# A change to a kernel

A Trainium2 kernel in raw Bass. Each change is traced through the code before it is run; then its result is given, and at the end why.

## The inputs

From the reference program:

~~~python
kernel_name = 'mk_seq_postln_d4_jaxref_r8_d5fde8'
~~~

The reference program's inputs, by name, type and shape:

~~~text
L0_attn_x: float32 [16, 256, 128]
L0_attn_w_down_q: float32 [64, 128]
L0_attn_w_down_kv: float32 [64, 128]
L0_attn_w_up_q: float32 [1024, 64]
L0_attn_w_up_k: float32 [1024, 64]
L0_attn_w_up_v: float32 [1024, 64]
L0_attn_w_out: float32 [128, 1024]
L0_attn_ln_scale: float32 [128]
L0_attn_ln_bias: float32 [128]
L0_ffn_norm_scale: float32 [128]
L0_ffn_w_router: float32 [8, 128]
L0_ffn_w_up: float32 [8, 512, 128]
L0_ffn_w_down: float32 [8, 128, 256]
L1_attn_Wq: float32 [128, 128]
L1_attn_bq: float32 [128]
L1_attn_Wk: float32 [128, 128]
L1_attn_bk: float32 [128]
L1_attn_Wv: float32 [128, 128]
L1_attn_bv: float32 [128]
L1_attn_Wo: float32 [128, 128]
L1_attn_bo: float32 [128]
L1_ffn_centroids: float32 [8, 128]
L1_ffn_routing_bias: float32 [8]
L1_ffn_Wfc_r: float32 [8, 512, 128]
L1_ffn_Wproj_r: float32 [8, 128, 512]
L1_ffn_Wfc_sh: float32 [2, 512, 128]
L1_ffn_Wproj_sh: float32 [2, 128, 512]
L2_attn_Wq: float32 [128, 128]
L2_attn_Wk: float32 [128, 128]
L2_attn_Wv: float32 [128, 128]
L2_attn_Wo: float32 [128, 128]
L2_attn_Wg: float32 [16, 128]
L2_attn_bg: float32 [16]
L2_ffn_router_w: float32 [128, 8]
L2_ffn_router_b: float32 [8]
L2_ffn_w1: float32 [8, 128, 128]
L2_ffn_b1: float32 [8, 128]
L2_ffn_w2: float32 [8, 128, 128]
L2_ffn_b2: float32 [8, 128]
L3_attn_Wq: float32 [128, 128]
L3_attn_bq: float32 [128]
L3_attn_Wk: float32 [128, 128]
L3_attn_bk: float32 [128]
L3_attn_Wv: float32 [128, 128]
L3_attn_bv: float32 [128]
L3_attn_Wa: float32 [16, 128]
L3_attn_ba: float32 [16]
L3_attn_Wb: float32 [16, 128]
L3_attn_bb: float32 [16]
L3_attn_conv_q: float32 [128, 1, 4]
L3_attn_conv_k: float32 [128, 1, 4]
L3_attn_conv_v: float32 [128, 1, 4]
L3_attn_Wo: float32 [128, 128]
L3_attn_bo: float32 [128]
L3_ffn_gate_W: float32 [128, 8]
L3_ffn_W1: float32 [8, 128, 64]
L3_ffn_b1: float32 [8, 64]
L3_ffn_W2: float32 [8, 64, 128]
L3_ffn_b2: float32 [8, 128]
L3_ffn_Ws1: float32 [128, 64]
L3_ffn_bs1: float32 [64]
L3_ffn_Ws2: float32 [64, 128]
L3_ffn_bs2: float32 [128]
L3_ffn_route_scale: float32 []
~~~

## The kernel

This version passes the check below. Parts that the changes do not touch are left out, as marked.

~~~python
from contextlib import ExitStack
import concourse.bass as bass
from concourse import mybir
from concourse.alu_op_type import AluOpType as ALU
F32 = mybir.dt.float32
F16 = mybir.dt.float16
U32 = mybir.dt.uint32
ACT = mybir.ActivationFunctionType
AX_X = mybir.AxisListType.X
P = 128
D = 128
SEQS, SEQ = 16, 256
TOK = SEQS * SEQ
BLK = 512
TPB = BLK // P
NBLK = TOK // BLK
SPB = BLK // SEQ
E = 8
HEADS0, DH0, RANK0 = 16, 64, 64
PAIRS = HEADS0 // 2
UNITS = PAIRS * 2 * SPB
DH = 8
CH0 = 4
CH1 = 4
NSH = 2
CAP = max(int(TOK * 1.25 / E), 4)
STEPS = 8
CPT = 2
TURNS = SEQ // (STEPS * CPT)
NSTEP = STEPS * CPT
LN_EPS = 1e-5
FILL = (0,4,4,4)
LNFILL = 0
RMS_EPS = 1e-6
L2_EPS = 1e-6
NEG = -1.0e30
VPER1, VPER2, VPER3, VPER4 = 280, 52, 48, 45
PPER1, PPER2, PPER4 = 7, 2, 2
class Count:
    def __init__(self, sem, per=1):
        self.sem, self.per = sem, per
    def at(self, turn, n=0):
        return turn * self.per + (n + 1)
class Steps:
    def __init__(self, eng, sem, turn, per):
        self.eng, self.sem, self.turn, self.per, self.n = eng, sem, turn, per, 0
    def do(self, instruction):
        instruction.then_inc(self.sem, 1)
        self.n += 1
    def sync(self):
        self.eng.wait_ge(self.sem, self.turn * self.per + self.n)
    def end(self):
        assert self.n == self.per, (self.n, self.per)
def build(nc, t, out):
    with ExitStack() as ctx:
        def sb(name, shape, dt=F32):
            return ctx.enter_context(nc.sbuf_tensor(name, shape, dt))
        def sem(name):
            return ctx.enter_context(nc.semaphore(name))
        ident = sb("ident", [P, P])
        rope_sin = sb("rope_sin", [P, SEQ])
        head_ones = sb("head_ones", [P, P])
        iota8 = sb("iota8", [P, E])
        sel_pair = sb("sel_pair", [E, E // 2, P])
        cols = sb("cols", [P, 24])
        wd0 = sb("wd0", [P, P])
        big1 = sb("big1", [P, CPT * STEPS * SEQS * (DH + 1)])
        wup0 = big1[:, 0:HEADS0 * DH0]
        vo0 = big1[:, HEADS0 * DH0:2 * HEADS0 * DH0].rearrange("p (a m) -> p a m", a=PAIRS)
        rope_cos = big1[:, 2 * HEADS0 * DH0:2 * HEADS0 * DH0 + SEQ]
        gated_keys = [big1[:, h * STEPS * SEQS * (DH + 1):(h + 1) * STEPS * SEQS * (DH + 1)]
                      .rearrange("p (t b e) -> p t b e", t=STEPS, b=SEQS) for h in range(CPT)]
        wr0 = sb("wr0", [P, E])
        big0 = sb("big0", [P, 5 * TOK])
        def parts(o, e, c):
            both = big0[:, o:o + e * c * P].bitcast(F16)
            return [both[:, n * e * c * P:(n + 1) * e * c * P].rearrange("p (e c m) -> p e c m", e=e, c=c)
                    for n in range(2)]
        up0 = parts(0, E, CH0)
        o = E * CH0 * P
        dn0 = parts(o, E, 2)
        o += E * 2 * P
        NE1 = E + NSH
        up1 = parts(o, NE1, CH1)
        o += NE1 * CH1 * P
        dn1 = parts(o, NE1, CH1)
        o += NE1 * CH1 * P
        up0_raw = big0[:, o:o + E * CH0 * P]
        dn0_raw = big0[:, o:o + E * 2 * P]
        assert o + E * CH0 * P <= 5 * TOK
        hist = [big0[:, n * TOK:(n + 1) * TOK] for n in range(5)]
        w1a = sb("w1a", [P, 4, P])
        bo1 = sb("bo1", [P, P])
        wr1 = sb("wr1", [P, E])
        rb1 = sb("rb1", [P, E])
        w2a = sb("w2a", [P, 2, P])
        wv2 = sb("wv2", [P, DH, P])
        wg2 = sb("wg2", [P, P])
        wo2 = sb("wo2", [P, DH, P])
        wr2 = sb("wr2", [P, E])
        rb2 = sb("rb2", [P, E])
        up2 = sb("up2", [P, E, P])
        dn2 = sb("dn2", [P, E, P])
        b1_2 = sb("b1_2", [P, E])
        b2_2 = sb("b2_2", [E, P])
        w3a = sb("w3a", [P, 3, P])
        wab3 = sb("wab3", [P, 2, P])
        conv3 = sb("conv3", [P, 3, 4])
        wo3 = sb("wo3", [P, DH, P])
        wr3 = sb("wr3", [P, E])
        up3 = sb("up3", [P, E // 2, P])
        dn3 = sb("dn3", [P, E // 2, P])
        b1_3 = sb("b1_3", [P, E // 2])
        b2_3 = sb("b2_3", [E + 1, P])
        ws1_3 = sb("ws1_3", [P, 64])
        ws2_3 = sb("ws2_3", [64, P])
        sel_e = sb("sel_e", [P, DH, P])
        LNS, LNB, RMSW, BQ1, BK1, BV1, BG2, BQ3, BK3, BV3, BA3, BB3, BO3, BS3, RS3 = range(15)
        def col(n):
            return cols[:, n:n + 1]
        x_tok = sb("x_tok", [P, TPB, P])
        x_new = sb("x_new", [P, TPB, P])
        x_t = sb("x_t", [P, BLK])
        x_in = sb("x_in", [P, TPB, P])
        x_out = sb("x_out", [P, TPB, P])
        x_parts = x_out[:, :, :].rearrange("p t m -> p (t m)").bitcast(F16)
        x_h, x_l = x_parts[:, 0:BLK], x_parts[:, BLK:2 * BLK]
        keep = sb("keep", [P, TOK // P, P])
        gate2 = sb("gate2", [P, TOK // P, E])
        stats = sb("stats", [P, TPB, 6])
        mv = sb("mv", [P, TPB, 2])
        vare = sb("vare", [P, TPB])
        rstd = sb("rstd", [P, TPB])
        eps_ln = sb("eps_ln", [P, TPB])
        eps_rms = sb("eps_rms", [P, TPB])
        mhalf = sb("mhalf", [P, 8])
        phalf = sb("phalf", [P, 8])
        ones = sb("ones", [P, 1])
        gate_scratch = sb("gate_scratch", [P, 1])
        score = sb("score", [P, TPB, E])
        score_r = sb("score_r", [P, TPB, E])
        top8 = sb("top8", [P, TPB, E])
        top8i = sb("top8i", [P, TPB, E], U32)
        top8f = sb("top8f", [P, TPB, 2])
        oh = sb("oh", [P, 2, TPB, E])
        ohs = sb("ohs", [P, 2, TPB, E])
        two = sb("two", [P, 2, TPB])
        dif = sb("dif", [P, TPB])
        wts = sb("wts", [P, 2, TPB])
        gates = sb("gates", [P, TPB, E])
        wides = [sb(f"wide{n}", [P, 2 * BLK]) for n in range(8)]
        room = [wides[n // 2][:, (n % 2) * BLK:(n % 2 + 1) * BLK] for n in range(16)]
        up1_raw = wides[8 - NE1 // 2:]
        keep_f = keep[:, :, :].rearrange("p k m -> p (k m)")
        dn1_raw = [keep_f[:, n * 2 * CH1 * P:(n + 1) * 2 * CH1 * P] for n in range(E // 2)] + [wides[2][:, :]]
        assert len(dn1_raw) == NE1 // 2 and 8 - NE1 // 2 > 2
        ps = [ctx.enter_context(nc.psum_tensor(f"ps{n}", [P, BLK], F32)) for n in range(8)]
        def tiles(ap):
            return ap.rearrange("p (t m) -> p t m", t=TPB)
        def halves(ap):
            return ap.rearrange("p (s q) -> p s q", s=2)
        loaded_x = Count(sem("loaded_x"))
        w_small = sem("w_small")
        w_up = [sem(f"w_up{n}") for n in range(1 + (E + NSH) // 2)]
        w_dn = [sem(f"w_dn{n}") for n in range(1 + (E + NSH) // 2)]
        w_late = sem("w_late")
        consts = sem("consts")
        vo_mm = sem("vo_mm")
        vo_done = sem("vo_done")
        x_taken = Count(sem("x_taken"))
        high_done, split_done = sem("high_done"), sem("split_done")
        class Norms:
            def __init__(self, tag, calls, turned):
                self.var = Count(sem(tag + "_var"), calls)
                self.rstd = Count(sem(tag + "_rstd"), calls)
                self.x = Count(sem(tag + "_x"), calls)
                self.tr = Count(sem(tag + "_tr"), turned)
                self.xt = Count(sem(tag + "_xt"), turned)
        def norm_stats(dve, st, nm, i, c, src):
            for k in range(TPB):
                st.do(dve.bn_stats(stats[:, k, :], src[:, k, :]))
            st.sync()
            st.do(dve.memset(gate_scratch[:, :], 0.0))
            for k in range(TPB):
                last = dve.bn_aggr(mv[:, k, :], stats[:, k, :])
                if k < TPB - 1:
                    st.do(last)
                else:
                    last.then_inc(nm.var.sem, 1)
        def rms_stats(dve, st, nm, i, c, src, sq):
            for k in range(TPB):
                last = dve.tensor_tensor_reduce(out=sq[:, k, :], in0=src[:, k, :], in1=src[:, k, :],
                                                scale=1.0 / D, scalar=0.0, op0=ALU.mult, op1=ALU.add,
                                                accum_out=mv[:, k, 1:2])
                if k < TPB - 1:
                    st.do(last)
                else:
                    last.then_inc(nm.var.sem, 1)
        def norm_rstd(pool, st, nm, i, c, eps):
            pool.wait_ge(nm.var.sem, nm.var.at(i, c))
            st.do(pool.tensor_tensor(vare[:, :], mv[:, :, 1], eps[:, :], ALU.add))
            st.sync()
            pool.tensor_tensor(rstd[:, :], vare[:, :], mhalf[:, 0:TPB], ALU.pow).then_inc(nm.rstd.sem, 1)
        def norm_apply(dve, st, nm, i, c, src, dst, centre=True):
            dve.wait_ge(nm.var.sem, nm.var.at(i, c))
            dve.wait_ge(nm.rstd.sem, nm.rstd.at(i, c))
            for k in range(TPB):
                if centre:
                    last = dve.tensor_scalar(dst[:, k, :], src[:, k, :], mv[:, k, 0:1], rstd[:, k:k + 1],
                                             ALU.subtract, ALU.mult)
                else:
                    last = dve.tensor_scalar(dst[:, k, :], src[:, k, :], rstd[:, k:k + 1], None, ALU.mult)
                if k < TPB - 1:
                    st.do(last)
                else:
                    last.then_inc(nm.x.sem, 1)
            st.sync()
            dve.wait_ge(nm.x.sem, nm.x.at(i, c))
        def norm_transpose(pe, nm, i, c, r, src, bank):
            pe.wait_ge(nm.x.sem, nm.x.at(i, c))
            for k in range(TPB):
                last = pe.transpose(bank[:, k * P:(k + 1) * P], src[:, k, :], ident[:, :])
            last.then_inc(nm.tr.sem, 1)
        def norm_copy(act, nm, i, r, dst, bank, scale=None, bias=None):
            act.wait_ge(nm.tr.sem, nm.tr.at(i, r))
            if scale is None:
                last = act.activation(dst[:, :], bank[:, :], ACT.Copy)
            else:
                last = act.activation(dst[:, :], bank[:, :], ACT.Identity, scale=scale,
                                      bias=0.0 if bias is None else bias)
            last.then_inc(nm.xt.sem, 1)
        def raw_parts():
            flat = lambda v: v.rearrange("p e c m -> p (e c m)")
            yield w_up[0], up0_raw, flat(up0[0]), flat(up0[1])
            for raws, arrived, w in ((up1_raw, w_up[1:], up1), (dn1_raw, w_dn[1:], dn1)):
                for n, raw in enumerate(raws):
                    two_e = slice(2 * n, 2 * n + 2)
                    yield arrived[n], raw[:, :], flat(w[0][:, two_e]), flat(w[1][:, two_e])
            yield w_dn[0], dn0_raw, flat(dn0[0]), flat(dn0[1])
        RAWS = 2 + 2 * (NE1 // 2)
        def hidden_parts(n):
            both = room[n].bitcast(F16)
            return both[:, 0:BLK], both[:, BLK:2 * BLK]
        def split_down(pe, bank, n, w, first, last_chunk, high, low):
            h_h, h_l = hidden_parts(n)
            pe.wait_ge(*high)
            for k in range(TPB):
                for m in range(2):
                    pe.matmul(bank[:, k * P:(k + 1) * P], h_h[:, k * P:(k + 1) * P], w[m],
                              start=(first and k == 0 and m == 0), stop=False, skip_group_check=True)
            pe.wait_ge(*low)
            for k in range(TPB):
                last = pe.matmul(bank[:, k * P:(k + 1) * P], h_l[:, k * P:(k + 1) * P], w[0],
                                 start=False, stop=last_chunk, skip_group_check=True)
            return last
        def low_1_done(i, n):
            if n < CH1:
                return h1_first.sem, h1_first.at(i, n)
            return h1_l[n % 2].sem, h1_l[n % 2].at(i, (n - CH1) // 2)
        def low_1(eng, i, x, odd):
            for n in range(CH1 * x + odd, CH1 * (x + 1), 2) if x else range(CH1):
                eng.wait_ge(h1.sem, h1.at(i, n))
                high, low = hidden_parts(n % (2 * CH1))
                if n < CH1 * x + 2 and x >= 2:
                    eng.wait_ge(dn1_mm.sem, dn1_mm.at(i, x - 2))
                eng.tensor_tensor(low, room[8 + n % 4][:, :], high, ALU.subtract).then_inc(low_1_done(i, n)[0], 1)
        def high_x(act, i, c):
            act.wait_ge(n1.xt.sem, n1.xt.at(i, 1 if c == 0 else 3))
            act.activation(x_h[:, :], x_t[:, :], ACT.Copy).then_inc(xh.sem, 1)
        def low_x(dve, i, c):
            dve.wait_ge(xh.sem, xh.at(i, c))
            dve.tensor_tensor(x_l[:, :], x_t[:, :], x_h[:, :], ALU.subtract).then_inc(xl.sem, 1)
        def split_mm(pe, bank, w, e, c, i, call, first):
            if first:
                pe.wait_ge(xh.sem, xh.at(i, call))
            pe.matmul(bank[:, :], w[0][:, e, c, :], x_h[:, :], start=True, stop=False)
            pe.matmul(bank[:, :], w[1][:, e, c, :], x_h[:, :], start=False, stop=False)
            if first:
                pe.wait_ge(xl.sem, xl.at(i, call))
            return pe.matmul(bank[:, :], w[0][:, e, c, :], x_l[:, :], start=False, stop=True)
        def keep_warm(pe, bank, count):
            for _ in range(count):
                pe.matmul(bank[:, :], up0[0][:, 0, 0, :], up0[0][:, 0, :, :], start=True, stop=True)
        def router_mm(pe, src_t, w, bank, done):
            for k in range(TPB):
                last = pe.matmul(bank[:, k * E:(k + 1) * E], src_t[:, k * P:(k + 1) * P], w[:, :],
                                 start=True, stop=True)
            last.then_inc(done.sem, 1)
        def top_two(dve, st, src):
            st.sync()
            st.do(dve.memset(gate_scratch[:, :], 0.0))
            for k in range(TPB):
                st.do(dve.max(top8[:, k, :], src[:, k, :]))
            st.sync()
            st.do(dve.memset(gate_scratch[:, :], 0.0))
            for k in range(TPB):
                st.do(dve.max_index(top8i[:, k, :], top8[:, k, :], src[:, k, :]))
            st.sync()
            st.do(dve.tensor_copy(top8f[:, :, :], top8i[:, :, 0:2]))
            st.sync()
            for n in range(2):
                st.do(dve.tensor_tensor(oh[:, n, :, :], iota8[:, :].unsqueeze(1).to_broadcast([P, TPB, E]),
                                        top8f[:, :, n:n + 1].to_broadcast([P, TPB, E]), ALU.is_equal))
        def pick_two(dve, st, src):
            st.sync()
            for n in range(2):
                st.do(dve.tensor_tensor(ohs[:, n, :, :], oh[:, n, :, :], src[:, :, :], ALU.mult))
            st.sync()
            st.do(dve.tensor_reduce(two[:, :, :].rearrange("p n t -> p (n t)"),
                                    ohs[:, :, :, :].rearrange("p n t e -> p (n t) e"), AX_X, ALU.add))
        def soft_two(dve, st, first, second, done):
            st.sync()
            dve.tensor_tensor(dif[:, :], first, second, ALU.subtract).then_inc(done.sem, 1)
        def soft_act(act, i, dif_done, done):
            act.wait_ge(dif_done.sem, dif_done.at(i))
            act.activation(wts[:, 0, :], dif[:, :], ACT.Sigmoid)
            act.activation(wts[:, 1, :], dif[:, :], ACT.Sigmoid, scale=-1.0).then_inc(done.sem, 1)
        def gate_sum(dve, st, dst):
            for n in range(2):
                st.do(dve.tensor_tensor(ohs[:, n, :, :], oh[:, n, :, :],
                                        wts[:, n, :].unsqueeze(2).to_broadcast([P, TPB, E]), ALU.mult))
            st.sync()
            st.do(dve.tensor_tensor(dst, ohs[:, 0, :, :], ohs[:, 1, :, :], ALU.add))
        def gated_add(dve, st, y, gate, src, dst):
            st.sync()
            for k in range(TPB):
                last = dve.scalar_tensor_tensor(out=dst[:, k, :], in0=y[:, k * P:(k + 1) * P],
                                                scalar=gate[:, k, :], in1=src[:, k, :],
                                                op0=ALU.mult, op1=ALU.add)
                if k < TPB - 1:
                    st.do(last)
            return last
        n1 = Norms("n1", 7, 6)
# ... lines 334 to 415 left out
        read = Count(sem("read"), NSTEP)
# ... lines 417 to 440 left out
        HS = SEQS // 2
# ... lines 442 to 446 left out
        def wide(n):
            return wides[n][:, :].rearrange("p (t b e) -> p t b e", t=STEPS, b=SEQS)
        block = ctx.enter_context(nc.Block())
        @block.sync
        def _(sp):
# ... lines 452 to 462 left out
            for name, raws, arrived in (("up1", up1_raw, w_up[1:]), ("dn1", dn1_raw, w_dn[1:])):
                for n, raw in enumerate(raws):
                    sp.dma_start(raw[:, :], t[name][:, 2 * n:2 * n + 2, :, :].rearrange("p e c m -> p (e c m)")
                                 ).then_inc(arrived[n], 16)
            sp.wait_ge(split_done, 1)
            sp.dma_start(dn0_raw, t["dn0"].rearrange("p e c m -> p (e c m)")).then_inc(w_dn[0], 16)
            for name, dst in (("up2", up2[:, :, :]), ("dn2", dn2[:, :, :]), ("b1_2", b1_2[:, :]),
# ... lines 470 to 549 left out
            def per_seq(n, t, g):
                v = hist[n].rearrange("p (b t) -> p b t", b=SEQS)[:, g * HS:(g + 1) * HS, bass.ds(t, 1)]
                return v.to_broadcast([P, HS, DH])
            def read_out(i, n):
                h, k = n // STEPS, n % STEPS
                for g in range(2):
                    last = pool.tensor_tensor(wide(4 + h)[:, k, g * HS:(g + 1) * HS, :],
                                              st3[g][(n + 1) % 2][:, :, 0:DH],
                                              per_seq(0, i * NSTEP + n, g), ALU.mult)
                last.then_inc(read.sem, 1)
            def delta_pool(i):
                for n in range(NSTEP):
                    for g in range(2):
                        pool.wait_ge(state[g].sem, i * NSTEP + (n + 1))
                        pool.tensor_tensor(decayed[g][:, :, :], st3[g][n % 2][:, :, 0:DH],
                                           per_seq(3, i * NSTEP + n, g), ALU.mult).then_inc(decay[g].sem, 1)
                    if n >= 1:
                        read_out(i, n - 1)
                for g in range(2):
                    pool.wait_ge(state[g].sem, i * NSTEP + (NSTEP + 1))
                read_out(i, NSTEP - 1)
# ... lines 571 to 579 left out
        def _(act):
# ... lines 581 to 585 left out
            for arrived, raw, high, low in raw_parts():
                act.wait_ge(arrived, 16)
                act.activation(high, raw, ACT.Copy).then_inc(high_done, 1)
            act.wait_ge(split_done, RAWS)
            with act.Fori(0, NBLK) as i:
                norm_copy(act, n1, i, 0, h_t, ps[6], scale=col(LNS), bias=col(LNB))
# ... lines 592 to 594 left out
                def copy_qk(p):
                    for w in range(2):
                        n = 2 * p + w
                        act.wait_ge(qk_mm.sem, qk_mm.at(i, n))
                        if n >= 2:
                            act.wait_ge(qk_rot.sem, qk_rot.at(i, n - 2))
                            act.wait_ge(qk_cos.sem, qk_cos.at(i, n - 2))
                        act.activation(qa[w][:, :], ps[w][:, :], ACT.Copy).then_inc(qk_cp.sem, 1)
# ... lines 603 to 659 left out
                def gelu_1(x):
                    for n in range(CH1 * x, CH1 * (x + 1)):
                        act.wait_ge(up1_mm.sem, up1_mm.at(i, n))
                        if x >= 2 and n % CH1 == 0:
                            act.wait_ge(dn1_mm.sem, dn1_mm.at(i, x - 2))
                        if n >= 4:
                            act.wait_ge(*low_1_done(i, n - 4))
                        act.activation(room[8 + n % 4][:, :], ps[n % 4][:, :], ACT.Gelu)
                        act.activation(hidden_parts(n % (2 * CH1))[0], ps[n % 4][:, :],
                                       ACT.Gelu).then_inc(h1.sem, 1)
                gelu_1(0)
                soft_act(act, i, d1, s1)
                for x in range(1, NE1):
                    gelu_1(x)
                norm_copy(act, n1, i, 4, x_t, ps[6])
                for w in range(2):
                    act.wait_ge(qk2_mm.sem, qk2_mm.at(i, w))
                    act.activation(room[3 + w][:, :], ps[w][:, :], ACT.Copy,
                                   scale=(float(DH) ** -0.5 if w == 0 else 1.0)).then_inc(qk2_cp.sem, 1)
                for w in range(2):
                    act.wait_ge(qk2_min.sem, qk2_min.at(i, w))
                    act.activation(room[5 + w][:, :], room[1 + w][:, :], ACT.Exp).then_inc(qk2_exp.sem, 1)
                act.wait_ge(qk2_mm.sem, qk2_mm.at(i, 2))
                act.activation(room[0][:, :], ps[2][:, :], ACT.Sigmoid, bias=col(BG2)).then_inc(qk2_cp.sem, 1)
                norm_copy(act, n1, i, 5, x_t, ps[6])
                soft_act(act, i, d2, s2)
            act.wait_ge(w_late, 16 * 17)
            with act.Fori(0, NBLK) as i:
                act.wait_ge(gt2_mm.sem, gt2_mm.at(i))
                act.activation(gt[0:E, :], ps[4][0:E, :], ACT.Copy).then_inc(gt2.sem, 1)
                for e in range(E):
                    act.wait_ge(xm2_mm.sem, xm2_mm.at(i, e))
                    if e >= 2:
                        act.wait_ge(up2_mm.sem, up2_mm.at(i, e - 2))
                    act.activation(room[2 + e % 2][:, :], ps[6 + e % 2][:, :], ACT.Copy).then_inc(xm2_cp.sem, 1)
                    act.wait_ge(up2_mm.sem, up2_mm.at(i, e))
                    if e >= 2:
                        act.wait_ge(dn2_mm.sem, dn2_mm.at(i, e - 2))
                    act.activation(room[4 + e % 2][:, :], ps[e % 2][:, :], ACT.Gelu,
                                   bias=b1_2[:, e:e + 1]).then_inc(h2.sem, 1)
                norm_copy(act, n2, i, 0, x_t, ps[6])
                for w, b in enumerate((BQ3, BK3, BV3)):
                    act.wait_ge(pre3_mm.sem, pre3_mm.at(i, w))
                    act.activation(padded[w][:, :, 2:2 + SEQ], halves(ps[w][:, :]), ACT.Silu,
                                   bias=col(b)).then_inc(pre3.sem, 1)
                for w in range(3):
                    act.wait_ge(conv.sem, conv.at(i, w))
                    act.activation(room[3 + w][:, :], room[6 + w][:, :], ACT.Silu).then_inc(csl.sem, 1)
                act.wait_ge(csl.sem, csl.at(i, 2))
                act.activation(room[6][:, :], room[3][:, :], ACT.Square)
                act.activation(room[7][:, :], room[4][:, :], ACT.Square).then_inc(sq3.sem, 1)
                for w, b in enumerate((BA3, BB3)):
                    act.wait_ge(pre3_mm.sem, pre3_mm.at(i, 3 + w))
                    act.activation(room[9 + w][:, :], ps[3 + w][:, :], ACT.Sigmoid,
                                   bias=col(b)).then_inc(pre3.sem, 1)
            def copy_rep(i, h):
                act.wait_ge(rep_mm.sem, rep_mm.at(i, h))
                for g in range(2):
                    for e in range(4):
                        for dst, bank in ((wide(h), ps[g]), (gated_keys[h], ps[2 + g])):
                            act.activation(dst[:, :, :, 4 * g + e],
                                           bank[:, e * P:(e + 1) * P].rearrange("p (b t) -> p t b", b=SEQS),
                                           ACT.Copy)
                bvv = hist[2].rearrange("p (b t) -> p t b", b=SEQS)
                act.activation(gated_keys[h][:, :, :, DH], bvv[:, bass.ds(i * NSTEP + h * STEPS, STEPS), :],
                               ACT.Copy).then_inc(rep_cp.sem, 1)
            def delta_act(i, last):
                for h in range(CPT):
                    if h == 0:
                        copy_rep(i, 1)
                    elif not last:
                        copy_rep(i + 1, 0)
                    act.wait_ge(o3_mm.sem, o3_mm.at(i, h))
                    o3v = hist[0].rearrange("p (b t) -> p b t", b=SEQS)
                    act.activation(o3v[:, :, bass.ds(i * NSTEP + h * STEPS, STEPS)],
                                   ps[4 + h][:, 0:STEPS * SEQS].rearrange("p (b t) -> p b t", b=SEQS),
                                   ACT.Identity, bias=col(BO3)).then_inc(o3.sem, 1)
            copy_rep(0, 0)
            with act.Fori(0, TURNS - 1) as i:
                delta_act(i, False)
            delta_act(TURNS - 1, True)
            with act.Fori(0, NBLK) as i:
                act.wait_ge(o3.sem, CPT * TURNS)
                act.activation(room[0][:, :], hist[0][:, bass.ds(i * BLK, BLK)], ACT.Copy).then_inc(o3_st.sem, 1)
                norm_copy(act, n4, i, 0, x_t, ps[6])
                act.wait_ge(sig3_in.sem, sig3_in.at(i))
                act.activation(score_r[:, :, :], score[:, :, :], ACT.Sigmoid).then_inc(sig3.sem, 1)
                for p in range(E // 2 + 1):
                    act.wait_ge(up3_mm.sem, up3_mm.at(i, p))
                    if p < E // 2:
                        act.activation(room[1 + p][:, :], ps[p % 2][:, :], ACT.Gelu,
                                       bias=b1_3[:, p:p + 1]).then_inc(h3.sem, 1)
                    else:
                        act.activation(room[1 + p][0:64, :], ps[p % 2][0:64, :], ACT.Gelu,
                                       bias=cols[0:64, BS3:BS3 + 1]).then_inc(h3.sem, 1)
                act.wait_ge(gt3_mm.sem, gt3_mm.at(i))
                act.activation(gt[0:E, :], ps[4][0:E, :], ACT.Copy).then_inc(gt3.sem, 1)
        @block.tensor
        def _(pe):
            pe.wait_ge(w_small, 16 * 22)
            for p in range(PAIRS):
                src = (room[1] if p < 4 else room[2])[:, (p % 4) * P:(p % 4 + 1) * P]
                for j in range(2):
                    rows = slice(j * 64, j * 64 + 64)
                    last = pe.matmul(ps[p // 4][rows, (p % 4) * P:(p % 4 + 1) * P],
                                     room[0][rows, p * RANK0:(p + 1) * RANK0], src[rows, :],
                                     start=True, stop=True)
            last.then_inc(vo_mm, 1)
            pe.wait_ge(vo_done, 2)
            with pe.Fori(0, NBLK) as i:
                norm_transpose(pe, n1, i, 0, 0, x_new, ps[6])
                pe.wait_ge(n1.xt.sem, n1.xt.at(i, 0))
                pe.matmul(ps[7][:, :], wd0[:, :], h_t[:, :], start=True, stop=True)
                for k in range(TPB):
                    last = pe.matmul(ps[5][:, k * RANK0:(k + 1) * RANK0], h_t[:, k * P:(k + 1) * P],
                                     wd0[:, RANK0:2 * RANK0], start=True, stop=True)
                last.then_inc(c_mm.sem, 1)
                pe.wait_ge(c_cp.sem, c_cp.at(i))
                def project(p):
                    for w in range(2):
                        rows = slice(w * 64, w * 64 + 64)
                        if p >= 1:
                            pe.wait_ge(qk_cp.sem, qk_cp.at(i, 2 * (p - 1) + w))
                        pe.matmul(ps[w][:, :], wup0[rows, p * P:(p + 1) * P], c_t[rows, :],
                                  start=True, stop=True).then_inc(qk_mm.sem, 1)
                project(0)
                for n in range(UNITS + 6):
                    if n < UNITS:
                        p, j, s = n // 4, (n // 2) % 2, n % 2
                        rows = slice(j * 64, j * 64 + 64)
                        pe.wait_ge(qk_rot.sem, qk_rot.at(i, 2 * p + 1))
                        if n >= 2:
                            pe.wait_ge(pr_exp.sem, pr_exp.at(i, n - 2))
                        q_r, k_r = rot[0][p % 2], rot[1][p % 2]
                        for q in range(2):
                            last = pe.matmul(ps[2 + n % 2][:, q * SEQ:(q + 1) * SEQ],
                                             q_r[rows, s * SEQ + q * P:s * SEQ + (q + 1) * P],
                                             k_r[rows, s * SEQ:(s + 1) * SEQ], start=True, stop=True)
                        last.then_inc(sc_mm.sem, 1)
                        if n % 4 == 0 and p + 1 < PAIRS:
                            project(p + 1)
                    if 0 <= n - 2 < UNITS:
                        m = n - 2
                        if m >= 2:
                            pe.wait_ge(pt_cp.sem, pt_cp.at(i, m - 2))
                        keep_warm(pe, ps[4 + m % 2], FILL[n % 4])
                        pe.wait_ge(pr_norm.sem, pr_norm.at(i, m))
                        for kt in range(2):
                            for q in range(2):
                                last = pe.transpose(ps[4 + m % 2][:, kt * SEQ + q * P:kt * SEQ + (q + 1) * P],
                                                    ex[m % 2][:, q * SEQ + kt * P:q * SEQ + (kt + 1) * P],
                                                    ident[:, :])
                        last.then_inc(pt_mm.sem, 1)
                    if 0 <= n - 3 < UNITS:
                        m = n - 3
                        p, j, s = m // 4, (m // 2) % 2, m % 2
                        pe.wait_ge(pt_cp.sem, pt_cp.at(i, m))
                        if m % 4 == 0 and p >= 1:
                            pe.wait_ge(ov_cp.sem, ov_cp.at(i, p - 1))
                        for kt in range(2):
                            last = pe.matmul(ps[6][j * 64:j * 64 + 64, s * SEQ:(s + 1) * SEQ],
                                             ck[:, (2 * s + kt) * RANK0:(2 * s + kt + 1) * RANK0],
                                             pts[m % 2][:, kt * SEQ:(kt + 1) * SEQ],
                                             start=(kt == 0), stop=(kt == 1))
                        last.then_inc(pv_mm.sem, 1)
                    if n >= 5 and (n - 5) % 4 == 3 and n - 5 < UNITS:
                        p = (n - 5) // 4
                        pe.wait_ge(ov_cp.sem, ov_cp.at(i, p))
                        for k in range(TPB):
                            last = pe.matmul(ps[7][:, k * P:(k + 1) * P], ovs[:, k * P:(k + 1) * P],
                                             vo0[:, p, :], start=(p == 0 and k == 0), stop=(p == PAIRS - 1),
                                             skip_group_check=True)
                        last.then_inc(y0_mm.sem, 1)
                norm_transpose(pe, n1, i, 2, 1, x_new, ps[6])
                pe.wait_ge(n1.xt.sem, n1.xt.at(i, 1))
                router_mm(pe, x_t, wr0, ps[7], r0_mm)
                pe.wait_ge(split_done, RAWS)
                def up_0(e):
                    for c in range(2):
                        n = 2 * e + c
                        if n >= 2:
                            pe.wait_ge(h0.sem, h0.at(i, n - 2))
                        for g in range(2):
                            last = split_mm(pe, ps[2 * c + g], up0, e, 2 * g + c, i, 0, n == 0 and g == 0)
                        last.then_inc(up0_mm.sem, 1)
                up_0(0)
                for e in range(E):
                    if e + 1 < E:
                        up_0(e + 1)
                    if e >= 2:
                        pe.wait_ge(acc0.sem, acc0.at(i, e - 2))
                    for c in range(2):
                        n = 2 * e + c
                        last = split_down(pe, ps[4 + e % 2], 2 + n % 4, [w[:, e, c, :] for w in dn0],
                                          c == 0, c == 1, (h0_h.sem, h0_h.at(i, n)), (h0_l.sem, h0_l.at(i, n)))
                    last.then_inc(dn0_mm.sem, 1)
                norm_transpose(pe, n1, i, 3, 2, x_tok, ps[6])
                pe.wait_ge(n1.xt.sem, n1.xt.at(i, 2))
                for w in range(3):
                    pe.matmul(ps[w][:, :], w1a[:, w, :], x_t[:, :], start=True, stop=True).then_inc(qkv1_mm.sem, 1)
                pe.wait_ge(qk1.sem, qk1.at(i))
                pe.matmul(ps[3][:, :], head_ones[:, :], room[0][:, :], start=True, stop=True).then_inc(co1_mm.sem, 1)
                pe.wait_ge(ov1.sem, ov1.at(i))
                for k in range(TPB):
                    last = pe.matmul(ps[4][:, k * P:(k + 1) * P], room[5][:, k * P:(k + 1) * P], w1a[:, 3, :],
                                     start=True, stop=True)
                last.then_inc(y1_mm.sem, 1)
                norm_transpose(pe, n1, i, 4, 3, x_tok, ps[6])
                pe.wait_ge(n1.xt.sem, n1.xt.at(i, 3))
                router_mm(pe, x_t, wr1, ps[7], r1_mm)
                def up_1(x):
                    for c in range(CH1):
                        n = CH1 * x + c
                        if n >= CH1:
                            pe.wait_ge(h1.sem, h1.at(i, n - CH1))
                        split_mm(pe, ps[n % 4], up1, x, c, i, 1, n == 0).then_inc(up1_mm.sem, 1)
                up_1(0)
                for x in range(NE1):
                    if x + 1 < NE1:
                        up_1(x + 1)
                    o = max(x - 1, 0)
                    if o >= 2 and x >= 2:
                        pe.wait_ge(acc1.sem, acc1.at(i, o - 2))
                    for c in range(CH1):
                        n = CH1 * x + c
                        last = split_down(pe, ps[4 + o % 2], n % (2 * CH1), [w[:, x, c, :] for w in dn1],
                                          c == 0 and x != 1, c == CH1 - 1,
                                          (h1.sem, h1.at(i, n)), low_1_done(i, n))
                    last.then_inc(dn1_mm.sem, 1)
                norm_transpose(pe, n1, i, 5, 4, x_tok, ps[6])
                pe.wait_ge(n1.xt.sem, n1.xt.at(i, 4))
                for w, wt in enumerate((w2a[:, 0, :], w2a[:, 1, :], wg2[:, :])):
                    pe.matmul(ps[w][:, :], wt, x_t[:, :], start=True, stop=True).then_inc(qk2_mm.sem, 1)
                def value_2(j):
                    if j >= 2:
                        pe.wait_ge(kv2.sem, kv2.at(i, j - 2))
                    pe.matmul(ps[3 + j % 2][:, :], wv2[:, j, :], x_t[:, :], start=True, stop=True).then_inc(v2_mm.sem, 1)
                value_2(0)
                value_2(1)
                for j in range(DH):
                    if j + 2 < DH:
                        value_2(j + 2)
                    pe.wait_ge(qs2.sem, qs2.at(i, j))
                    for k in range(TPB):
                        last = pe.matmul(ps[7][:, k * P:(k + 1) * P], room[9 + j % 2][:, k * P:(k + 1) * P],
                                         wo2[:, j, :], start=(j == 0 and k == 0), stop=(j == DH - 1),
                                         skip_group_check=True)
                    last.then_inc(y2_mm.sem, 1)
                norm_transpose(pe, n1, i, 6, 5, x_tok, ps[6])
                pe.wait_ge(n1.xt.sem, n1.xt.at(i, 5))
                router_mm(pe, x_t, wr2, ps[7], r2_mm)
            pe.wait_ge(s2_done, 1)
            for n in range(2):
                last = pe.matmul(ps[0][0:E, n:n + 1], load2[:, n, :], ones[:, :], start=True, stop=True)
            last.then_inc(fix_mm, 1)
            pe.wait_ge(w_late, 16 * 17)
            with pe.Fori(0, NBLK) as i:
                pe.wait_ge(taken2.sem, taken2.at(i))
                for k in range(TPB):
                    last = pe.transpose(ps[4][0:E, k * P:(k + 1) * P], gates[:, k, :], ident[:, :])
                last.then_inc(gt2_mm.sem, 1)
                pe.wait_ge(gt2.sem, gt2.at(i))
                for k in range(TPB):
                    last = pe.matmul(ps[5][:, k * P:(k + 1) * P], gt[0:E, k * P:(k + 1) * P], b2_2[:, :],
                                     start=True, stop=True)
                last.then_inc(bias2_mm.sem, 1)
                def turn_2(e):
                    pe.wait_ge(xm2.sem, xm2.at(i, e))
                    if e >= 2:
                        pe.wait_ge(xm2_cp.sem, xm2_cp.at(i, e - 2))
                    for k in range(TPB):
                        last = pe.transpose(ps[6 + e % 2][:, k * P:(k + 1) * P],
                                            room[e % 2][:, k * P:(k + 1) * P], ident[:, :])
                    last.then_inc(xm2_mm.sem, 1)
                turn_2(0)
                for e in range(E + 1):
                    if e + 1 < E:
                        turn_2(e + 1)
                    if e < E:
                        pe.wait_ge(xm2_cp.sem, xm2_cp.at(i, e))
                        if e >= 2:
                            pe.wait_ge(h2.sem, h2.at(i, e - 2))
                        pe.matmul(ps[e % 2][:, :], up2[:, e, :], room[2 + e % 2][:, :],
                                  start=True, stop=True).then_inc(up2_mm.sem, 1)
                    if e >= 1:
                        m = e - 1
                        pe.wait_ge(h2.sem, h2.at(i, m))
                        if m >= 2:
                            pe.wait_ge(acc2.sem, acc2.at(i, m - 2))
                        for k in range(TPB):
                            last = pe.matmul(ps[2 + m % 2][:, k * P:(k + 1) * P],
                                             room[4 + m % 2][:, k * P:(k + 1) * P], dn2[:, m, :],
                                             start=True, stop=True)
                        last.then_inc(dn2_mm.sem, 1)
                norm_transpose(pe, n2, i, 0, 0, x_tok, ps[6])
                pe.wait_ge(n2.xt.sem, n2.xt.at(i))
                for w in range(5):
                    wt = w3a[:, w, :] if w < 3 else wab3[:, w - 3, :]
                    pe.matmul(ps[w][:, :], wt, x_t[:, :], start=True, stop=True).then_inc(pre3_mm.sem, 1)
                pe.wait_ge(sq3.sem, sq3.at(i))
                for w in range(2):
                    for k in range(TPB):
                        last = pe.matmul(ps[5][:, w * TPB + k:w * TPB + k + 1],
                                         room[6 + w][:, k * P:(k + 1) * P], ones[:, :], start=True, stop=True)
                last.then_inc(ss3_mm.sem, 1)
                pe.wait_ge(rn3.sem, rn3.at(i))
                for w in range(2):
                    for k in range(TPB):
                        n = w * TPB + k
                        last = pe.matmul(ps[6 + w][:, k * P:(k + 1) * P], rn[:, n:n + 1].to_broadcast([P, P]),
                                         ident[:, :], start=True, stop=True)
                    last.then_inc(rb3_mm.sem, 1)
            def replicate(i, h, first):
                if first:
                    pe.wait_ge(taken3.sem, NBLK)
                else:
                    pe.wait_ge(rep_cp.sem, i * CPT + h)
                for n, src in enumerate((hist[1], hist[4])):
                    kv = src.rearrange("p (b t) -> p b t", b=SEQS)[:, :, bass.ds(i * NSTEP + h * STEPS, STEPS)]
                    for e in range(DH):
                        last = pe.matmul(ps[2 * n + e // 4][:, (e % 4) * P:(e % 4 + 1) * P], sel_e[:, e, :], kv,
                                         start=True, stop=True)
                last.then_inc(rep_mm.sem, 1)
            def project_3(i, h):
                pe.wait_ge(read.sem, read.at(i, STEPS * (h + 1) - 1))
                for e in range(DH):
                    last = pe.matmul(ps[4 + h][:, 0:STEPS * SEQS], wo3[:, e, :],
                                     wide(4 + h)[:, :, :, e].rearrange("p t b -> p b t"),
                                     start=(e == 0), stop=(e == DH - 1))
                last.then_inc(o3_mm.sem, 1)
            def delta_pe(i, last):
                replicate(i, 1, False)
                project_3(i, 0)
                if not last:
                    replicate(i + 1, 0, False)
                project_3(i, 1)
            replicate(0, 0, True)
            with pe.Fori(0, TURNS - 1) as i:
                delta_pe(i, False)
            delta_pe(TURNS - 1, True)
            with pe.Fori(0, NBLK) as i:
                pe.wait_ge(o3_st.sem, o3_st.at(i))
                for k in range(TPB):
                    last = pe.transpose(ps[6][:, k * P:(k + 1) * P], room[0][:, k * P:(k + 1) * P], ident[:, :])
                last.then_inc(o3_tr.sem, 1)
# ... lines 1005 to 1020 left out
                def gate_rows(p):
                    if p >= 2:
                        pe.wait_ge(hg3.sem, hg3.at(i, p - 2))
                    pe.matmul(ps[2 + p % 2][:, :], sel_pair[:, p, :], gt[0:E, :],
                              start=True, stop=True).then_inc(gb3_mm.sem, 1)
# ... lines 1026 to 1045 left out
        def _(dve):
# ... lines 1047 to 1049 left out
            for n, (_, raw, high, low) in enumerate(raw_parts()):
                dve.wait_ge(high_done, n + 1)
                dve.tensor_tensor(low, raw, high, ALU.subtract).then_inc(split_done, 1)
            dve.wait_ge(split_done, RAWS)
            x_tf, x_nf, x_if = (v[:, :, :].rearrange("p k m -> p (k m)") for v in (x_tok, x_new, x_in))
            with dve.Fori(0, NBLK) as i:
# ... lines 1056 to 1115 left out
                def gated_hidden(e):
                    for c in range(2):
                        n = 2 * e + c
                        dve.wait_ge(sl0.sem, sl0.at(i, n))
                        if n >= 4:
                            dve.wait_ge(h0_h.sem, h0_h.at(i, n - 4))
                            dve.wait_ge(h0_l.sem, h0_l.at(i, n - 4))
                        dve.tensor_tensor(room[8 + n % 4][:, :], ps[2 * c][:, :], room[n % 2][:, :],
                                          ALU.mult).then_inc(h0.sem, 1)
# ... lines 1125 to 1193 left out
                def key_value(j):
                    dve.wait_ge(v2_mm.sem, v2_mm.at(i, j))
                    if j >= 2:
                        dve.wait_ge(sc2.sem, sc2.at(i, j - 2))
                    dve.tensor_tensor(room[11 + j % 2][:, :], ps[3 + j % 2][:, :], room[2][:, :],
                                      ALU.mult).then_inc(kv2.sem, 1)
# ... lines 1200 to 1359 left out
def rope_tables():
    import numpy as np
    inv = 1.0 / 10000.0 ** (np.arange(0, DH0, 2, dtype=np.float32) / DH0)
    freqs = np.outer(np.arange(SEQ, dtype=np.float32), inv)
    cos = np.concatenate([np.cos(freqs), np.cos(freqs)], -1)[:, ::2]
    sin = np.concatenate([np.sin(freqs), np.sin(freqs)], -1)[:, ::2]
    cos_rows = np.repeat(cos.T, 2, axis=0)
    sin_rows = np.repeat(sin.T, 2, axis=0)
    sin_rows[0::2] *= -1.0
    return (np.tile(cos_rows, (2, 1)).astype(np.float32), np.tile(sin_rows, (2, 1)).astype(np.float32))
def kernel(**inputs):
# ... lines 1371 to 1375 left out
    def rows(v):
        return np.broadcast_to(v, (P,) + v.shape)
    def column(v):
        return np.broadcast_to(v.reshape(-1, 1), (v.size, 1)) if v.size == P else rows(v.reshape(1))
# ... lines 1380 to 1436 left out
    for name, v in a.items():
# ... lines 1438 to 1441 left out
        t[name] = nc.dram_tensor("in_" + name, v.shape, F32, kind="ExternalInput").ap()
    out = nc.dram_tensor("out", (SEQS, SEQ, D), F32, kind="ExternalOutput").ap()
# ... lines 1444 to 1446 left out
~~~

## The check

Each version is built for the chip and then run in the instruction-level simulator with its race detector on. The run must end, and the outputs must be finite and agree with the reference within bounds. A version can fail by a data race, a semaphore race, a deadlock, NaN or inf, wrong values, a read of memory that it has not written, or a refusal by the build. The simulator fills memory that was never written with NaN and refuses most reads of bytes that still belong to an earlier tile. The race detector takes semaphore waits and drains, with what follows from them, as order. Queue order serves between TensorE's matmuls and transposes, except in the row-tile case below; on another engine it does not order a compute instruction's write after an earlier compute instruction's read, whatever the distance. It also counts as data races, when nothing orders them, two engines on one PSUM bank and 32-partition quadrant, reads included; two matmuls from different row tiles of one tiling mode into one bank and quadrant; and two Pool instructions in which different Q7 cores both read or both write the same 16 partitions, the cores being counted from each operand's start partition. A wait on an engine's compute instruction covers its earlier compute instructions. Most reads of SBUF or PSUM bytes last written under another tensor's name are refused, padding included.

## Change 1, to the kernel above

~~~diff
--- before.py
+++ after.py
@@ -30,7 +30,9 @@
 NSTEP = STEPS * CPT
 LN_EPS = 1e-5
 FILL = (0,4,4,4)
-LNFILL = 0
+NORM_FILL = (28,34,22,20,22,20)
+XT_FILL = 4
+FILL_2 = (0,)
 RMS_EPS = 1e-6
 L2_EPS = 1e-6
 NEG = -1.0e30
@@ -217,10 +219,14 @@
             st.sync()
             dve.wait_ge(nm.x.sem, nm.x.at(i, c))
         def norm_transpose(pe, nm, i, c, r, src, bank):
+            if nm is n1:
+                keep_warm(pe, bank, NORM_FILL[r])
             pe.wait_ge(nm.x.sem, nm.x.at(i, c))
             for k in range(TPB):
                 last = pe.transpose(bank[:, k * P:(k + 1) * P], src[:, k, :], ident[:, :])
             last.then_inc(nm.tr.sem, 1)
+            if nm is n1:
+                keep_warm(pe, ps[7], XT_FILL)
         def norm_copy(act, nm, i, r, dst, bank, scale=None, bias=None):
             act.wait_ge(nm.tr.sem, nm.tr.at(i, r))
             if scale is None:
@@ -899,6 +905,8 @@
                 for j in range(DH):
                     if j + 2 < DH:
                         value_2(j + 2)
+                    if j == 0:
+                        keep_warm(pe, ps[7], FILL_2[0])
                     pe.wait_ge(qs2.sem, qs2.at(i, j))
                     for k in range(TPB):
                         last = pe.matmul(ps[7][:, k * P:(k + 1) * P], room[9 + j % 2][:, k * P:(k + 1) * P],
~~~

### Trace

1. The hunks, in order.
   - Constants: `LNFILL` goes. `NORM_FILL` (six counts), `XT_FILL = 4` and `FILL_2 = (0,)` come in.
   - `norm_transpose`: for `n1`, `NORM_FILL[r]` filler matmuls into `bank` (always `ps[6]`) stand before the wait on `nm.x`, and 4 into `ps[7]` follow the transposes. Each filler reads `up0[0]` in `big0`.
   - `value_2` loop: at `j == 0`, `keep_warm(pe, ps[7], FILL_2[0])`.
   - No semaphore changes.

2. Indices and shapes. The `n1` calls pass r = 0, 1, 2, 3, 4, 5, so `NORM_FILL[r]` stays within six entries. The `n2` and `n4` calls skip the filler. `LNFILL` has no printed use. One filler has a 128x128 fp16 stationary operand and a moving operand of 4*128 = 512 columns, and writes 512 fp32, exactly one bank. The existing `FILL` matmuls have the same form. `FILL_2[0]` is 0, so the last hunk issues nothing.

3. Does the fill into `ps[6]` meet another engine's read?
   - r=0, i>=1: the last reader is ACT's `norm_copy(act, n1, i, 5, ...)`. PE waited `n1.xt.at(i, 5)` before `router_mm` of the previous trip.
   - r=1: the readers of the attention output in `ps[6]` signal `ov_cp`, and PE waits `ov_cp.at(i, 7)` before the last `vo0` matmuls.
   - r=2 to 5: PE has waited the preceding `n1.xt` entry each time.
   
   The printed waits therefore cover the copies out of that bank.

4. Does the fill into `ps[7]` destroy something still wanted? It follows PE's wait on `n1.x`, incremented by DVE in `norm_apply`. At r=1 and r=5 the normalised input comes from `y0` and `y2`, whose consumer lines are left out, but it must precede that norm. At r=0, 2 and 4, earlier router scores are what the bank held; at r=3 it held the r=2 filler sums. The next useful writer is `wd0`, `router_mm`, or `y2` at `j == 0 and k == 0` with `start`. The Trainium skill's PSUM page says that a first matmul with this flag clears the bits of the whole bank on its quadrants, so filler sums do not enter later groups. At i=0, r=0 no printed score precedes it.

5. Who writes `up0[0]` before the first filler? The first item of `raw_parts()` is `w_up[0], up0_raw, flat(up0[0]), flat(up0[1])`. ACT waits `w_up[0] >= 16` and writes the high half by `act.activation(high, raw, ACT.Copy).then_inc(high_done, 1)`. Only that instruction fills the weights and moving columns the filler reads.

6. PE on trip i=0: `pe.wait_ge(w_small, 16 * 22)`, the `vo_mm` matmuls, `pe.wait_ge(vo_done, 2)`, then `norm_transpose(pe, n1, i, 0, 0, ...)`. Its first new action is `keep_warm(pe, ps[6], 28)`, before `n1.x`. Neither `high_done` nor `split_done` has been waited on; the first `pe.wait_ge(split_done, RAWS)` comes later, after router 0.

7. Could `vo_done` imply the split? Its incrementing lines are left out. `vo_mm` releases the copies of `ps[0]` and `ps[1]` into `vo0`. The printed split loops increment only `high_done` and `split_done`, and both ACT and DVE go straight from those loops through `split_done >= RAWS` into their main loop. Any ACT or DVE increment of `vo_done` in startup code thus precedes that engine's split loop; Pool cannot read PSUM. No printed edge orders ACT's activation before PE's filler.

8. Why did the old `FILL` matmuls not meet this? They run after `pe.wait_ge(n1.xt.sem, n1.xt.at(i, 0))`. ACT increments that in `norm_copy` after its own `split_done >= RAWS` wait, so `up0` was complete. The new r=0 filler lies before that chain begins.

9. On i=0, then, ACT writes `up0[0]` and PE reads the same bytes with no order. That is a data race on any timing. On timing, ACT also has `w_up[0]` to await, so PE may additionally see unwritten NaN. The filler result in `ps[6]` is overwritten by the transposes, so wrong final values are not the concern.

10. The unordered pair in step 9 is certain on every schedule; the unwritten read depends on when the split lands. The bank checks closed. The forecast is a data race on `up0[0]` in the first trip, with an unwritten read as the close alternative.

Verdict before the run: it fails with a data race (chance of passing: 5 in 100).

### Result

The version read memory that it had not written, or went out of bounds.

~~~text
RuntimeError: Attempt to read data for sbuf tensor big0 (id: 15) accessed memory that's uninitialized
~~~

## Trying a fix

Steps 5 to 7 and the timing half of step 9 found this fault. The message's big0 contains up0[0], which the r=0 filler reads before ACT's first high split lands. PE must wait high_done >= 1 once before its loop; that count covers everything keep_warm reads.

~~~diff
--- before.py
+++ after.py
@@ -773,4 +773,5 @@
             last.then_inc(vo_mm, 1)
             pe.wait_ge(vo_done, 2)
+            pe.wait_ge(high_done, 1)
             with pe.Fori(0, NBLK) as i:
                 norm_transpose(pe, n1, i, 0, 0, x_new, ps[6])
~~~

The first high_done increment belongs to the activation that writes all of up0[0], so every filler follows its writer. ACT makes the later increments in order, after the counted one, and reaching the first needs only the load, not the PE loop, as far as the printed lines show. The remaining risk is a hidden bank race: left-out readers of ps[6] or ps[7] that the fillers might overtake. The printed waits make that unlikely. Chance of passing: 88 in 100.

The patched version passed the check.

The run confirms that the one added wait suffices in the simulator; the patched version was not run on a chip. The patch cures the fault: `high_done` is raised first by the activation that writes `up0[0]`. It adds no wait for the other splits. It gives up filling while that first load and copy are in progress; every filler count stays. Before the run, that the load and the copy need nothing from PE's loop rested partly on left-out startup lines; the run ended, so the added wait does not deadlock.

## Why change 1 failed

The deciding rule is the checker's: most reads of memory never written are refused, a matmul's reads of its operands among them. The missing order is in the code. Before the change the `FILL` matmuls were protected by `n1.xt.at(i, 0)`, as step 8 found.

On a chip the same read could take stale bytes. The transposes then write every column of `ps[6]` that the filler wrote. The patched version keeps its fillers before the same transposes and its outputs agree with the reference, so in the simulator the transposes overwrite the filler's sums. For the unpatched version on a chip, harm to results was not tested.

The trace in hindsight. Steps 5 to 8 reached the real cause, and the unordered pair of step 9 is real. The error lies in the forecast of step 10, which ranked the outcome: "a data race on `up0[0]` in the first trip", with the unwritten read as "the close alternative"; the verdict repeats it. That the race would be reported first was assumed. The code before the loop argued the other way: PE needs `w_small` and `vo_done`, while ACT must also meet `w_up[0]`. Step 9 noted this delay and did not let it decide. No earlier write of those bytes is printed, so an early read finds them unwritten, and the stated check refuses such a read. The printed text fixes no arrival time for `vo_done` or `w_up[0]`, so the order was likely rather than certain.

To carry over. When filler matmuls are moved ahead of a kernel's first waits, check who first writes their operands and which wait covers that write; if the writer is also the slower path, forecast an unwritten read before a race.
